# A change to a kernel

A Trainium2 kernel in raw Bass. Each change is traced through the code before it is run; then its result is given, and at the end why.

## The inputs

From the reference program:

~~~python
kernel_name = 'mk_seq_preln_d1_jaxref_r8_98e748'
_drawn_inputs = setup_inputs
def setup_inputs(seed: int=0):
    np.random.seed(seed)
    _w = jnp.asarray
    def _L0_attn_setup():
        import jax, jax.numpy as jnp
        import numpy as np
        FEATS = 128
        HEAD = 16
        HEAD_DIM = FEATS // HEAD
        EPS = 1e-12
        def _l2norm(t):
            n = jnp.sqrt(jnp.sum(t * t, axis=-1, keepdims=True))
            return t / jnp.maximum(n, EPS)
        key = jax.random.key(seed)
        ks = jax.random.split(key, 10)
        s = 0.02
        inp = {'x': jax.random.normal(ks[0], (4, 256, FEATS), dtype=jnp.float32), 'Wq': jax.random.normal(ks[1], (FEATS, FEATS), dtype=jnp.float32) * s, 'bq': jnp.zeros((FEATS,), dtype=jnp.float32), 'Wk': jax.random.normal(ks[2], (FEATS, FEATS), dtype=jnp.float32) * s, 'bk': jnp.zeros((FEATS,), dtype=jnp.float32), 'Wv': jax.random.normal(ks[3], (FEATS, FEATS), dtype=jnp.float32) * s, 'bv': jnp.zeros((FEATS,), dtype=jnp.float32), 'Wo': jax.random.normal(ks[4], (FEATS, FEATS), dtype=jnp.float32) * s, 'bo': jnp.zeros((FEATS,), dtype=jnp.float32), 'm': jnp.full((HEAD,), 0.5, dtype=jnp.float32)}
        return inp
    _L0_attn_in = _L0_attn_setup()
    def _L0_ffn_setup():
        import jax, jax.numpy as jnp
        import numpy as np
        B, S, H, E, K = (4, 256, 128, 8, 2)
        F = 4 * H
        key = jax.random.key(seed)
        ks = jax.random.split(key, 6)
        s_h = 1.0 / np.sqrt(H)
        s_f = 1.0 / np.sqrt(F)
        return {'x': jax.random.normal(ks[0], (B, S, H), dtype=jnp.float32), 'Wg': jax.random.uniform(ks[1], (E, H), minval=-s_h, maxval=s_h, dtype=jnp.float32), 'w1': jax.random.uniform(ks[2], (E, H, F), minval=-s_h, maxval=s_h, dtype=jnp.float32), 'b1': jax.random.uniform(ks[3], (E, F), minval=-s_h, maxval=s_h, dtype=jnp.float32), 'w2': jax.random.uniform(ks[4], (E, F, H), minval=-s_f, maxval=s_f, dtype=jnp.float32), 'b2': jax.random.uniform(ks[5], (E, H), minval=-s_f, maxval=s_f, dtype=jnp.float32)}
    _L0_ffn_in = _L0_ffn_setup()
    _d = {'L0_attn_x': _L0_attn_in['x'], 'L0_attn_Wq': _L0_attn_in['Wq'], 'L0_attn_bq': _L0_attn_in['bq'], 'L0_attn_Wk': _L0_attn_in['Wk'], 'L0_attn_bk': _L0_attn_in['bk'], 'L0_attn_Wv': _L0_attn_in['Wv'], 'L0_attn_bv': _L0_attn_in['bv'], 'L0_attn_Wo': _L0_attn_in['Wo'], 'L0_attn_bo': _L0_attn_in['bo'], 'L0_attn_m': _L0_attn_in['m'], 'L0_ffn_Wg': _L0_ffn_in['Wg'], 'L0_ffn_w1': _L0_ffn_in['w1'], 'L0_ffn_b1': _L0_ffn_in['b1'], 'L0_ffn_w2': _L0_ffn_in['w2'], 'L0_ffn_b2': _L0_ffn_in['b2']}
    _x0 = _d['L0_attn_x']
    _d['L0_attn_x'] = jax.random.normal(jax.random.fold_in(jax.random.key(seed), 1), (16, 256, 128), dtype=_x0.dtype)
    del _x0
    return _d
def setup_inputs(seed=0):
    import zlib
    import numpy as np
    out = dict(_drawn_inputs(seed))
    spreads = {'L0_attn_bq': (0.0, 0.597),
     'L0_attn_bk': (0.0, 0.298),
     'L0_attn_bv': (0.0, 0.297),
     'L0_attn_bo': (0.0, 0.1),
     'L0_attn_m': (0.5, 0.6)}
    factors = {'L0_attn_Wk': 3.393, 'L0_attn_Wv': 3.557, 'L0_ffn_b1': 8.0, 'L0_ffn_b2': 6.768}
    for name, (base, spread) in spreads.items():
        noise = np.random.default_rng([zlib.crc32(name.encode()), seed]).standard_normal(out[name].shape)
        drawn = base * np.exp(spread * noise) if base else spread * noise
        out[name] = jnp.asarray(drawn.astype(out[name].dtype))
    for name, factor in factors.items():
        out[name] = (out[name] * factor).astype(out[name].dtype)
    return out
~~~

## The kernel

This version passes the check below. Parts that the changes do not touch are left out, as marked.

~~~python
from contextlib import ExitStack
import numpy as np
import concourse.bass as bass
from concourse import mybir
P = 128
F32 = mybir.dt.float32
F32R = mybir.dt.float32r
BF16 = mybir.dt.bfloat16
I32 = mybir.dt.int32
ALU = mybir.AluOpType
ACT = mybir.ActivationFunctionType
AX = mybir.AxisListType.X
LN_EPS = 1e-5
L2_EPS = 1e-12
def moe_block(nc, x, Wq, bq, Wk, bk, Wv, bv, Wo, bo, m, Wg, w1, b1, w2, b2, out, xs, ys):
    NB, S, D = x.shape
    HEADS = m.shape[0]
    HD = D // HEADS
    E, _, F = w1.shape
    FC = F // P
    K = 2
    T = NB * S
    NT = T // P
    G = 4
    NG = NT // G
    BG = G * P // S
    TB = S // P
    R = 2
    SLOT = R * P
    REGION = T + SLOT
    ROW = D + 1
    NS = K * T // SLOT + E - 1
    ESH = (E - 1).bit_length()
    U = 8
    NR = (NS + 1) // U
    V = 11
    NREST = NS - E
    SENT_OUT = K * T
    AHEAD = 3
    EARLY = NG - 3
    SCATTERED = 16 * G * K
    CHUNKS = [(0, 1), (1, 2), (2, NG // 2), (NG // 2, NG)]
# ... lines 43 to 46 left out
    with ExitStack() as ctx:
        def sb(name, shape, dt=F32):
            return ctx.enter_context(nc.sbuf_tensor(name, shape, dt))
        def pb(name, shape, dt=F32):
            return ctx.enter_context(nc.psum_tensor(name, shape, dt))
        def sem(name):
            return ctx.enter_context(nc.semaphore(name))
# ... lines 54 to 61 left out
        bob = sb("bob", [1, D + E])
# ... lines 63 to 69 left out
        b1s = sb("b1s", [E * FC, P])
        b1c = sb("b1c", [P, E * FC])
        mcol = sb("mcol", [P, 1])
        ident = sb("ident", [P, P])
        headmask = sb("headmask", [P, P])
        negmean = sb("negmean", [P, P])
        onerow = sb("onerow", [1, P])
        tri = sb("tri", [P, P], BF16)
        ones = sb("ones", [P, P], BF16)
        eps = sb("eps", [P, 1])
        warm = sb("warm", [P, 2])
        enum = sb("enum", [P, G, K, E])
        enumi = sb("enumi", [P, G, K, E], I32)
        regbase = sb("regbase", [P, G, E])
        regbasei = sb("regbasei", [P, G, E], I32)
        dest = sb("dest", [P, NT, K], I32)
        sidx = sb("sidx", [1, NREST])
        sidxi = sb("sidxi", [1, NREST], I32)
# ... lines 88 to 117 left out
        bestall = sb("bestall", [P, NT, E])
        bidx = sb("bidx", [P, G, E], mybir.dt.uint32)
        sel = sb("sel", [P, 2, G, K, E])
        mask = sb("mask", [P, NG, G, E], BF16)
        pos = sb("pos", [P, G, E])
        spos = sb("spos", [P, G, K, E])
        slot = sb("slot", [P, 2, G, K], I32)
        cnt = sb("cnt", [1, E])
        cnti = sb("cnti", [1, E], I32)
# ... lines 127 to 136 left out
        least = sb("least", [1, 2])
        go = sb("go", [1, 2], I32)
        RING = 7 * P
# ... lines 140 to 146 left out
        ptab = sb("ptab", [1, E], I32)
# ... lines 148 to 151 left out
        xt = [ring[:, j * R * ROW:(j + 1) * R * ROW].rearrange("p (a f) -> p a f", a=R) for j in range(V)]
        xTh = sb("xTh", [P, 2, SLOT], F32R)
        xTl = sb("xTl", [P, 2, SLOT], F32R)
        hThl = sb("hThl", [P, 2, 2, FC, SLOT], F32R)
        hTh, hTl = hThl[:, 0], hThl[:, 1]
        hT = w1s[:].rearrange("p e f -> p (e f)")[:, 0:2 * FC * SLOT].rearrange("p (q c t) -> p q c t", q=2, c=FC)
        stage = sb("stage", [P, 2, 2, F], F32R)
# ... lines 159 to 170 left out
        psQ = pb("psQ", [P, 512])
        psKV = pb("psKV", [P, 512])
        psG = pb("psG", [P, 512])
        psO = pb("psO", [P, 1024])
        psXK, psMT = psKV[:, 0:BG * D], psKV[:, BG * D:2 * BG * D]
        psGM = psG[:, 0:BG * (D + E)].rearrange("p (b f) -> p b f", b=BG)
        psPos = psG[:, 320:320 + G * E].rearrange("p (g e) -> p g e", g=G)
        psCnt = psQ[0:1, 64:64 + E]
        psUX = psG[:, 352:352 + G * E].rearrange("p (g e) -> p g e", g=G)
        psO4 = psO[:].rearrange("p (a q) -> p a q", a=2)[:, :, 0:2 * (D + E)].rearrange("p a (b f) -> p a b f", b=2)
        psXT = [psX[:, 0:SLOT], psO[:, 512:512 + SLOT]]
# ... lines 182 to 196 left out
        s_w = sem("s_w")
        s_ws = sem("s_ws")
        s_bo = sem("s_bo")
        s_w2h = sem("s_w2h")
        s_w2l = sem("s_w2l")
        s_st1 = sem("s_st1")
        s_half1 = sem("s_half1")
# ... lines 204 to 239 left out
        s_mask = sem("s_mask")
        s_row = sem("s_row")
        s_psW = sem("s_psW")
        s_b1 = sem("s_b1")
# ... lines 244 to 247 left out
        s_pos = sem("s_pos")
        s_sp = sem("s_sp")
        s_slot = sem("s_slot")
        s_scat = [sem(f"s_scat{i}") for i in range(2)]
        s_go = sem("s_go")
        s_cnt = sem("s_cnt")
        s_tb = sem("s_tb")
        s_ptab = sem("s_ptab")
        s_tab = sem("s_tab")
# ... lines 257 to 281 left out
        def after(eng, s, v):
            if not isinstance(v, int) or v > 0:
                eng.wait_ge(s, v)
        STEPS = range(-2, NG + 4)
        XSTEPS = [c[0] for c in CHUNKS]
        def group(g):
            return 0 <= g < NG
        def chunk(g):
            return [g in range(*c) for c in CHUNKS].index(True)
        def experts(eng, i):
            v = eng.value_load(epack[0:1, i:i + 1], min_val=0, max_val=E ** U - 1)
            return {i * U + j: (v >> (j * ESH)) & (E - 1) for j in range(U) if i * U + j < NS}
        def tiles_of(t, g):
            return t[:, bass.ds(g * G, G)]
        @block.sync
        def _(sp):
            def vector(v):
                return v.rearrange("(a f) -> a f", a=1)
# ... lines 300 to 314 left out
            for c in (2, 3):
                at = slice(CHUNKS[c][0] * BG, CHUNKS[c][1] * BG)
                sp.dma_start(xin_v[:, at], x_v[:, at]).then_inc(s_xin[c], 16)
            sp.dma_start(b1s[:], b1.rearrange("e (c p) -> (e c) p", p=P)).then_inc(s_wb, 16)
            sp.dma_start(w1s[:], w1.rearrange("e d f -> d e f")).then_inc(s_wb, 16)
            sp.dma_start(w2s[:].rearrange("p e (c d) -> p e c d", c=FC),
                         w2.rearrange("e (c p) d -> p e c d", p=P)).then_inc(s_w2, 16)
            sp.dma_start(b2bc[:], b2.partition_broadcast(P)).then_inc(s_b2, 16)
            for p in range(2):
                sp.wait_ge(s_scat[p], (EARLY + 1 - p) // 2 * SCATTERED)
            sp.wait_ge(s_go, 4)
            arrived = [sp.value_load(go[0:1, p:p + 1], min_val=(EARLY + 1 - p) // 2 * SCATTERED, max_val=NG // 2 * SCATTERED)
                       for p in range(2)]
            sp.wait_ge(s_x2, EARLY + 1)
            sp.wait_ge(s_xn, EARLY + 1)
            for p in range(2):
                sp.wait_ge(s_scat[p], arrived[p])
            def load(s, r):
                v = s % V
                after(sp, s_back[v], 16 * R * (s // V))
                sp.dma_start(xt[v], xs[bass.ds(r, SLOT), :].rearrange("(p a) f -> p a f", a=R)).then_inc(s_xt[v], 16)
            for s in range(E):
                load(s, s * REGION)
            sp.wait_ge(s_pad, 16 * 2 * R)
            sp.wait_ge(s_ptab, 1)
            for e in range(E):
                r = sp.value_load(ptab[0:1, e:e + 1], min_val=0, max_val=E * REGION - SLOT)
                sp.dma_start(xs[bass.ds(r, SLOT), :], xs[E * REGION:E * REGION + SLOT, :]).then_inc(s_pad2, 16)
            def region_row(s):
                return sp.value_load(rtab[0:1, s - E:s - E + 1], min_val=0, max_val=E * REGION)
            def weights(s):
                e = sp.value_load(etab[0:1, s - E:s - E + 1], min_val=0, max_val=E - 1)
                sp.wait_ge(s_psH, 2 * (s - 1))
                sp.dma_start(stage_v[:, s % 2:s % 2 + 1], w1hl_v[:, bass.ds(e, 1), :, :]).then_inc(s_stage[s % 2], 16)
# ... lines 349 to 370 left out
        def _(pool):
            pool.memset(ident[:], 0.0)
            pool.memset(negmean[:], -1.0 / D)
            pool.memset(onerow[:], 1.0 / D)
            pool.memset(eps[:], LN_EPS)
            pool.memset(headmask[:], 1.0)
            pool.memset(tri[:], 1.0)
            pool.memset(padrow[:], 0.0)
# ... lines 379 to 390 left out
            pool.affine_select(out=hm, in_=hm, compare_op=ALU.is_ge, fill=0.0, base=0,
                               pattern=[[-HD, HEADS], [0, HD]], channel_multiplier=1).then_inc(s_const, 1)
            pool.wait_ge(s_const, 1)
            pool.affine_select(out=hm, in_=hm, compare_op=ALU.is_ge, fill=0.0, base=HD - 1,
                               pattern=[[HD, HEADS], [0, HD]], channel_multiplier=-1).then_inc(s_const, 1)
            pool.iota(padrow[:, D:ROW].bitcast(I32), pattern=[[0, 1]], base=SENT_OUT,
                      channel_multiplier=0).then_inc(s_zero, 1)
            pool.iota(enumi[:], pattern=[[0, G], [0, K], [1, E]], base=0, channel_multiplier=0)
            pool.iota(regbasei[:], pattern=[[0, G], [REGION, E]], base=0, channel_multiplier=0)
            pool.iota(dest[:], pattern=[[K * S, NB], [K, TB], [1, K]], base=0,
                      channel_multiplier=K * TB)
            pool.iota(sidxi[:], pattern=[[1, NREST]], base=0, channel_multiplier=0).then_inc(s_iota, 1)
            xs_bound = pool.to_reg(E * REGION - 1)
            ys_bound = pool.to_reg(K * T - 1)
# ... lines 405 to 425 left out
        def _(pe):
            def centred(dst, src, bias):
                mm = pe.matmul(dst, negmean[:], src, start=True, stop=bias is None)
                if bias is not None:
                    mm = pe.matmul(dst, onerow[:], bias, start=False, stop=True)
                return mm
# ... lines 432 to 446 left out
            def turn_x(g):
                if group(g):
                    after(pe, s_qT, g - 1)
                    if g == 0:
                        pe.wait_ge(s_ws, 2)
                    pe.wait_ge(s_xn, g + 1)
                    for j in range(G):
                        mm = pe.transpose(psX[:, j * P:(j + 1) * P], xn[:, g % 2, j, :], ident[:])
                    mm.then_inc(s_psX, 1)
            def project(g):
                if group(g):
                    pe.wait_ge(s_xnT, g + 1)
                    if g == 0:
                        pe.wait_ge(s_w, 3)
                    after(pe, s_qk, g)
                    for j in range(G):
                        mm = pe.matmul(psQK[:, j * 2 * D:(j + 1) * 2 * D], xnT[:, j, :], wqk[:], start=True, stop=True)
                    mm.then_inc(s_psQK, 1)
            def share_of_x(g):
                if group(g):
                    pe.wait_ge(s_xnT, g + 1)
                    after(pe, s_gm, g)
                    after(pe, s_pos, g - 1)
                    for j in range(G):
                        mm = pe.matmul(psUX[:, j, :], xnT[:, j, :], wgT[:], start=True, stop=True)
                    mm.then_inc(s_psU, 1)
            def keys_of_x(g):
                if group(g):
                    pe.wait_ge(s_qk, g + 1)
                    after(pe, s_mt, g)
                    for b in range(BG):
                        for t in range(TB):
                            mm = pe.matmul(psXK[:, b * D:(b + 1) * D], xn[:, g % 2, b * TB + t, :],
                                           qk[:, g % 2, b * TB + t, D:2 * D], start=t == 0, stop=t == TB - 1)
                    mm.then_inc(s_psXK, 1)
            def turn_q(g):
                if group(g):
                    pe.wait_ge(s_qk, g + 1)
                    after(pe, s_qT, g)
                    pe.wait_ge(s_xnT, min(g + 2, NG))
                    for j in range(G):
                        mm = pe.transpose(psX[:, j * P:(j + 1) * P], qk[:, g % 2, j, 0:D], ident[:])
                    mm.then_inc(s_psQ, 1)
            def values(g):
                if group(g):
                    pe.wait_ge(s_xk, g + 1)
                    pe.matmul(psMT, wv[:], xk[:], start=True, stop=True).then_inc(s_psMT, 1)
            def out_weights(g):
                if group(g):
                    pe.wait_ge(s_mt, g + 1)
                    pe.wait_ge(s_ux, g + 1)
                    for b in range(BG):
                        mm = pe.matmul(psGM[:, b, :], mt[:, b * D:(b + 1) * D], wog[:], start=True, stop=True)
                    mm.then_inc(s_psGM, 1)
            def attend(g):
                if group(g):
                    after(pe, s_x2, g)
                    if g == 0:
                        pe.wait_ge(s_ws, 4)
                    for a in range(G // 2):
                        pe.matmul(psO4[:, a], onerow[:], bob[:].unsqueeze(1).to_broadcast([1, 2, D + E]),
                                  start=True, stop=False)
                    pe.wait_ge(s_qT, g + 1)
                    pe.wait_ge(s_gm, g + 1)
                    for j in range(G):
                        mm = pe.matmul(psO4[:, j // 2, j % 2, :], qT[:, j, :], gm[:, j // TB, :], start=False, stop=j % 2 == 1)
                    mm.then_inc(s_psO, 1)
            def places(g):
                if group(g):
                    if g == EARLY:
                        pe.wait_ge(s_b1, 1)
                        counts(0, g)
                    after(pe, s_pos, g)
                    pe.wait_ge(s_gm, min(g + 2, NG))
                    for h in range(g):
                        for j in range(G):
                            pe.matmul(psPos, ones[:], mask[:, h, j:j + 1, :].to_broadcast([P, G, E]),
                                      start=h == 0 and j == 0, stop=False)
                    if g == NG - 1:
                        pe.wait_ge(s_go, 1)
                        counts(0, g)
                    pe.wait_ge(s_mask, g + 1)
                    pe.matmul(psPos, tri[:], mask[:, g], start=g == 0, stop=False)
                    for j in range(G - 1):
                        mm = pe.matmul(psPos[:, j + 1:G, :], ones[:], mask[:, g, j:j + 1, :].to_broadcast([P, G - 1 - j, E]),
                                       start=False, stop=j == G - 2)
                    mm.then_inc(s_psPos, 1)
            def counts(lo, hi):
                for h in range(lo, hi):
                    for j in range(G):
                        mm = pe.matmul(psCnt, ones[:, 0:1], mask[:, h, j, :], start=h == 0 and j == 0,
                                       stop=j == G - 1 and (h == NG - 1 or h == EARLY - 1 and hi == EARLY))
                return mm
            def turn_b1():
                pe.wait_ge(s_wb, 16 * 2)
                pe.transpose(psQ[:, 0:E * FC], b1s[:], ident[0:E * FC, 0:E * FC]).then_inc(s_psW, 1)
            def count():
                counts(NG - 1, NG).then_inc(s_cnt, 1)
            def warm_up():
                pe.wait_ge(s_qT, NG)
                for _ in range(12):
                    pe.matmul(psX[:], ones[:], ones[:].unsqueeze(1).to_broadcast([P, G, P]), start=True, stop=True)
            for n in STEPS:
                if n == 2:
                    turn_b1()
                out_weights(n - 1)
                turn_x(n + 1)
                if n - 2 == NG - 1:
                    warm_up()
                places(n - 2)
                if n - 2 == NG - 1:
                    count()
                attend(n - 1)
                share_of_x(n)
                keys_of_x(n)
                project(n + 1)
                turn_q(n)
                values(n)
            pe.wait_ge(s_x2, NG)
            pe.wait_ge(s_b1, 1)
            def turn_in(s):
                q, v = s % 2, s % V
                pe.wait_ge(s_xt[v], (s // V + 1) * 16)
                after(pe, s_xTl, s - 1)
                for a in range(R):
                    mm = pe.transpose(psXT[q][:, a * P:(a + 1) * P], xt[v][:, a, 0:D], ident[:])
                mm.then_inc(s_psXT, 1)
            def up(s):
                q = s % 2
                if s == 1:
                    pe.wait_ge(s_tb, 1)
                if s < E:
                    pe.wait_ge(s_w1l, s + 1)
# ... lines 580 to 625 left out
        def _(act):
# ... lines 627 to 629 left out
            act.wait_ge(s_eb, 3)
            act.activation(mcol[:], mcol[:], ACT.Exp, scale=-float(np.log(S))).then_inc(s_eb, 1)
            def rows(g):
                if group(g):
                    after(act, s_scat[g % 2], g // 2 * SCATTERED)
                    act.wait_ge(s_shift2, g + 1)
                    for j in range(G):
                        t = g * G + j
                        a = act.activation(row[:, g % 2, j, :, 0:D], x2[:, t:t + 1, :].to_broadcast([P, K, D]),
                                           ACT.Identity, bias=shift2[:, t:t + 1], scale=rstd2[:, t:t + 1])
                    a.then_inc(s_row, 1)
            def turned_x(g):
                if group(g):
                    act.wait_ge(s_psX, g + 1)
                    after(act, s_psU, g)
                    act.copy(xnT[:], psX[:].rearrange("p (g t) -> p g t", g=G)).then_inc(s_xnT, 1)
            def deviation_of_x(c):
                at = slice(CHUNKS[c][0] * G, CHUNKS[c][1] * G)
                act.wait_ge(s_var1, c + 1)
                act.activation(std1[:, at], var1[:, at], ACT.Sqrt, bias=eps[:, 0:1], scale=1.0 / D).then_inc(s_std1, 1)
            def deviation_of_x2(g):
                if group(g):
                    act.wait_ge(s_var2, g + 1)
                    act.activation(std2[:], var2[:], ACT.Sqrt, bias=eps[:, 0:1], scale=1.0 / D).then_inc(s_std2, 1)
            def squares(g):
                if group(g):
                    act.wait_ge(s_psQK, g + 1)
                    after(act, s_n2r, g)
                    act.activation(sq[:].rearrange("p a d -> p (a d)"), psQK[:], ACT.Square).then_inc(s_sq, 1)
            def keys(g):
                if group(g):
                    act.wait_ge(s_psXK, g + 1)
                    act.copy(xk[:], psXK).then_inc(s_xk, 1)
            def normalised(g):
                if group(g):
                    act.wait_ge(s_shift1, chunk(g) + 1)
                    for j in range(G):
                        t = g * G + j
                        a = act.activation(xn[:, g % 2, j, :], xin[:, t, :], ACT.Identity,
                                           bias=shift1[:, t:t + 1], scale=rstd1[:, t:t + 1])
                    a.then_inc(s_xn, 1)
            def turned_q(g):
                if group(g):
                    act.wait_ge(s_psQ, g + 1)
                    act.copy(qT[:], psX[:].rearrange("p (g t) -> p g t", g=G)).then_inc(s_qT, 1)
            def norms(g):
                if group(g):
                    act.wait_ge(s_n2, g + 1)
                    act.activation(nrm[:], n2[:], ACT.Sqrt).then_inc(s_nrm, 1)
            def out_weights(g):
                if group(g):
                    act.wait_ge(s_psGM, g + 1)
                    act.copy(gm[:], psGM).then_inc(s_gm, 1)
            def high_w1(e):
                if 0 <= e < E:
                    act.wait_ge(s_wb, 16 * 2)
                    act.copy(w1hl[:, e, 0, :], w1s[:, e, :]).then_inc(s_w1h, 1)
            def high_w2(e):
                if 0 <= e < E:
                    act.wait_ge(s_w2, 16)
                    act.copy(w2p[:, e, :, 0, :], w2s[:, e, :].rearrange("p (c d) -> p c d", c=FC)).then_inc(s_w2h, 1)
            for n in STEPS:
                out_weights(n - 2)
                rows(n - 3)
                turned_x(n)
                keys(n - 1)
                high_w2(n - 2)
# ... lines 697 to 712 left out
            def turned_in(s):
                act.wait_ge(s_psXT, s + 1)
                after(act, s_psH, 2 * (s - 1))
                act.copy(xTh[:, s % 2, :], psXT[s % 2]).then_inc(s_xTh, 1)
# ... lines 717 to 726 left out
            def high(s):
                q = s % 2
                after(act, s_psY, s - 1)
                for i in range(2):
                    act.wait_ge(s_h, 2 * s + i + 1)
                    act.copy(hTh[:, q, 2 * i:2 * i + 2, :], hT[:, q, 2 * i:2 * i + 2, :]).then_inc(s_hTh, 1)
# ... lines 733 to 756 left out
        def _(dve):
# ... lines 758 to 766 left out
            def weights():
                dve.wait_ge(s_pw, 1)
                dve.tensor_copy(wgT[:], psQ[:, 0:E]).then_inc(s_ws, 1)
                dve.wait_ge(s_pw, 2)
                dve.tensor_copy(woT[:], psX[:, 0:D]).then_inc(s_ws, 1)
                dve.wait_ge(s_pw, 3)
                dve.tensor_tensor(wqk[:], psQK[:, 0:2 * D], wqk[:], ALU.add).then_inc(s_w, 1)
                dve.wait_ge(s_pw, 4)
                dve.tensor_tensor(wv[:], psO[:, 0:D], wv[:], ALU.add).then_inc(s_w, 1)
                dve.wait_ge(s_pw, 5)
                dve.tensor_tensor(wgT[:], psG[:, 0:E], wgT[:], ALU.add).then_inc(s_w, 1)
                dve.wait_ge(s_pw, 6)
                dve.wait_ge(s_bo, 32)
                dve.tensor_copy(wog[:, D:D + E], psKV[:, 0:E]).then_inc(s_ws, 1)
                dve.tensor_scalar(bob[0:1, 0:D], bob[0:1, 0:D], float(D), None, ALU.mult)
                dve.tensor_scalar(bob[0:1, D:D + E], psKV[0:1, E:2 * E], float(D), None, ALU.mult).then_inc(s_ws, 1)
                dve.wait_ge(s_eb, 4)
                dve.wait_ge(s_const, 2)
                dve.tensor_scalar(headmask[:], headmask[:], mcol[:, 0:1], None, ALU.mult).then_inc(s_cf, 1)
                dve.wait_ge(s_cf, 2)
                dve.wait_ge(s_ws, 4)
            def stats_of_x(c):
                lo, hi = CHUNKS[c][0] * G, CHUNKS[c][1] * G
                dve.wait_ge(s_xin[c], 16)
                for t in range(lo, hi):
                    b = dve.bn_stats(stats1[:, t, :], xin[:, t, :])
                b.then_inc(s_st1, 1)
# ... lines 794 to 803 left out
            def shift_of_x(c):
                at = slice(CHUNKS[c][0] * G, CHUNKS[c][1] * G)
                dve.wait_ge(s_std1, c + 1)
                dve.reciprocal(rstd1[:, at], std1[:, at]).then_inc(s_rstd1, 1)
                dve.scalar_tensor_tensor(out=mms1[:, at], in0=sv1[:, at, 0], scalar=0.5, in1=std1[:, at],
                                         op0=ALU.mult, op1=ALU.subtract).then_inc(s_rstd1, 1)
                dve.wait_ge(s_rstd1, 2 * c + 2)
                dve.scalar_tensor_tensor(out=shift1[:, at], in0=mms1[:, at], scalar=-1.0, in1=rstd1[:, at],
                                         op0=ALU.mult, op1=ALU.mult).then_inc(s_shift1, 1)
            def stats_of_x2(g):
                if group(g):
                    dve.wait_ge(s_x2, g + 1)
                    for j in range(G):
                        b = dve.bn_stats(stats2[:, j, :], tiles_of(x2, g)[:, j, :])
                    b.then_inc(s_st2, 1)
            def moments(g):
                if group(g):
                    dve.wait_ge(s_st2, g + 1)
                    dve.tensor_tensor(sv2[:], stats2[:, :, 1:3], stats2[:, :, 4:6], ALU.add)
                    dve.tensor_tensor(md2[:], stats2[:, :, 1], stats2[:, :, 4], ALU.subtract).then_inc(s_half2, 1)
            def squared(g):
                if group(g):
                    dve.wait_ge(s_half2, 2 * g + 1)
                    dve.tensor_tensor(md2[:], md2[:], md2[:], ALU.mult).then_inc(s_half2, 1)
            def variance(g):
                if group(g):
                    dve.wait_ge(s_half2, 2 * g + 2)
                    dve.scalar_tensor_tensor(out=var2[:], in0=md2[:], scalar=D / 4.0, in1=sv2[:, :, 1],
                                             op0=ALU.mult, op1=ALU.add).then_inc(s_var2, 1)
            def scale_and_shift(g):
                if group(g):
                    dve.wait_ge(s_std2, g + 1)
                    dve.reciprocal(tiles_of(rstd2, g), std2[:]).then_inc(s_rstd2, 1)
                    dve.wait_ge(s_rstd2, g + 1)
                    dve.scalar_tensor_tensor(out=tiles_of(shift2, g), in0=sv2[:, :, 0], scalar=-0.5, in1=tiles_of(rstd2, g),
                                             op0=ALU.mult, op1=ALU.mult).then_inc(s_shift2, 1)
            def sums_of_squares(g):
                if group(g):
                    dve.wait_ge(s_sq, g + 1)
                    dve.tensor_reduce(n2[:], sq[:], AX, ALU.add).then_inc(s_n2r, 1)
            def bounded(g):
                if group(g):
                    dve.wait_ge(s_n2r, g + 1)
                    dve.tensor_scalar(n2[:], n2[:], L2_EPS * L2_EPS, None, ALU.max).then_inc(s_n2, 1)
            def inverse_norms(g):
                if group(g):
                    dve.wait_ge(s_nrm, g + 1)
                    dve.reciprocal(rn[:], nrm[:]).then_inc(s_rn, 1)
            def unit_qk(g):
                if group(g):
                    dve.wait_ge(s_rn, g + 1)
                    dve.tensor_tensor(qk[:, g % 2].rearrange("p g (h d) -> p (g h) d", d=HD),
                                      psQK[:].rearrange("p (a d) -> p a d", d=HD),
                                      rn[:].unsqueeze(2).to_broadcast([P, G * 2 * HEADS, HD]), ALU.mult).then_inc(s_qk, 1)
            def heads(g):
                if group(g):
                    dve.wait_ge(s_psMT, g + 1)
                    dve.tensor_tensor(mt[:].rearrange("p (b f) -> p b f", b=BG),
                                      psMT.rearrange("p (b f) -> p b f", b=BG),
                                      headmask[:].unsqueeze(1).to_broadcast([P, BG, D]), ALU.mult).then_inc(s_mt, 1)
            def share_of_x(g):
                if group(g):
                    dve.wait_ge(s_psU, g + 1)
                    dve.tensor_tensor(tiles_of(uxall, g), psUX, tiles_of(std1, g).unsqueeze(2).to_broadcast([P, G, E]),
                                      ALU.mult).then_inc(s_ux, 1)
# ... lines 869 to 877 left out
            def largest(g):
                if group(g):
                    dve.wait_ge(s_u, g + 1)
                    for j in range(G):
                        b = dve.max(tiles_of(bestall, g)[:, j, :], u[:, j, :])
                    b.then_inc(s_best, 1)
            def where_largest(g):
                if group(g):
                    dve.wait_ge(s_best, g + 1)
                    for j in range(G):
                        b = dve.max_index(bidx[:, j, :], tiles_of(bestall, g)[:, j, :], u[:, j, :])
                    b.then_inc(s_bidx, 1)
            def chosen(g):
                if group(g):
                    dve.wait_ge(s_bidx, g + 1)
                    dve.tensor_tensor(sel[:, g % 2], enum[:], bidx[:, :, 0:K].unsqueeze(3).to_broadcast([P, G, K, E]),
                                      ALU.is_equal).then_inc(s_sel, 1)
            def either(g):
                if group(g):
                    dve.wait_ge(s_sel, g + 1)
                    dve.tensor_tensor(mask[:, g], sel[:, g % 2, :, 0, :], sel[:, g % 2, :, 1, :], ALU.add).then_inc(s_mask, 1)
            def places(g):
                if group(g):
                    dve.wait_ge(s_psPos, g + 1)
                    if g == EARLY:
                        dve.tensor_reduce(least[0:1, 0:1], psCnt, AX, ALU.min).then_inc(s_go, 1)
                    dve.tensor_tensor(pos[:], psPos, regbase[:], ALU.add).then_inc(s_pos, 1)
                    dve.wait_ge(s_pos, g + 1)
                    dve.tensor_tensor(spos[:], sel[:, g % 2], pos[:].unsqueeze(2).to_broadcast([P, G, K, E]),
                                      ALU.mult).then_inc(s_sp, 1)
                    dve.wait_ge(s_sp, g + 1)
                    after(dve, s_scat[g % 2], g // 2 * SCATTERED)
                    with nc.allow_low_precision(reason="row numbers below 2**24, summed in float32"):
                        dve.tensor_reduce(slot[:, g % 2], spos[:], AX, ALU.add)
                    dve.tensor_copy(row[:, g % 2, :, :, D:ROW].bitcast(I32).rearrange("p g k a -> p g (k a)"),
                                    dest[:, g * G:(g + 1) * G, :]).then_inc(s_slot, 1)
                    if g == EARLY:
                        dve.wait_ge(s_go, 1)
                        dve.tensor_scalar(least[0:1, 1:2], least[0:1, 0:1], float(SLOT), float(SCATTERED),
                                          ALU.is_lt, ALU.mult).then_inc(s_go, 1)
                        dve.wait_ge(s_go, 2)
                        for p in range(2):
                            landed = (EARLY + 1 - p) // 2
                            dve.tensor_scalar(go[0:1, p:p + 1], least[0:1, 1:2], float(NG // 2 - landed),
                                              float(landed * SCATTERED), ALU.mult, ALU.add).then_inc(s_go, 1)
            def turned_b1():
                dve.wait_ge(s_psW, 1)
                dve.tensor_copy(b1c[:], psQ[:, 0:E * FC]).then_inc(s_b1, 1)
            def low_w1(e):
                if 0 <= e < E:
                    dve.wait_ge(s_w1h, e + 1)
                    dve.tensor_tensor(w1hl[:, e, 1, :], w1s[:, e, :], w1hl[:, e, 0, :].bitcast(F32),
                                      ALU.subtract).then_inc(s_w1l, 1)
            def low_w2(e):
                if 0 <= e < E:
                    dve.wait_ge(s_w2h, e + 1)
                    dve.tensor_tensor(w2p[:, e, :, 1, :], w2s[:, e, :].rearrange("p (c d) -> p c d", c=FC),
                                      w2p[:, e, :, 0, :].bitcast(F32), ALU.subtract).then_inc(s_w2l, 1)
            def counted():
                dve.wait_ge(s_cnt, 1)
                dve.scalar_tensor_tensor(out=ptab[:], in0=psCnt, scalar=float(SLOT), in1=regbase[0:1, 0, :],
                                         op0=ALU.max, op1=ALU.add).then_inc(s_ptab, 1)
                dve.tensor_scalar(cnti[:], psCnt, float(SLOT - 1), None, ALU.add).then_inc(s_tb, 1)
                dve.wait_ge(s_tb, 1)
                dve.tensor_scalar(tilesi[:], cnti[:], SLOT.bit_length() - 1, None, ALU.logical_shift_right).then_inc(s_tb, 1)
            def further_tiles():
                dve.wait_ge(s_tb, 2)
                dve.tensor_scalar(tiles[:], tilesi[:], -1.0, 0.0, ALU.add, ALU.max).then_inc(s_tb, 1)
                dve.wait_ge(s_tb, 3)
                dve.tensor_tensor_scan(tend[:], onee[:], tiles[:], 0.0, ALU.mult, ALU.add)
                dve.tensor_scalar(tinc[:], tiles[:], -float(SLOT), float(REGION), ALU.mult, ALU.add).then_inc(s_tb, 1)
            def experts_passed():
                dve.wait_ge(s_tb, 4)
                dve.tensor_tensor(past[:], sidx[:].unsqueeze(2).to_broadcast([1, NREST, E]),
                                  tend[:].unsqueeze(1).to_broadcast([1, NREST, E]), ALU.is_ge).then_inc(s_tb, 1)
            def passed_rows():
                dve.wait_ge(s_tb, 5)
                dve.tensor_reduce(esum[:], past[:], AX, ALU.add)
                dve.tensor_tensor(pinc[:], past[:], tinc[:].unsqueeze(1).to_broadcast([1, NREST, E]),
                                  ALU.mult).then_inc(s_tb, 1)
            def expert_digits():
                dve.wait_ge(s_tb, 6)
                dve.tensor_scalar(etabf[0:1, E:NS], esum[:], float(E - 1), None, ALU.min)
                dve.tensor_reduce(rsum[:], pinc[:], AX, ALU.add).then_inc(s_tb, 1)
# ... lines 962 to 972 left out
            def log_gates():
                dve.tensor_tensor(dlog[:], bestall[:], bestall[:, :, 0:1].to_broadcast([P, NT, E]),
                                  ALU.subtract).then_inc(s_dt, 1)
                dve.wait_ge(s_dt, 1)
                dve.tensor_tensor(dlog[:], dlog[:], rstd2[:].unsqueeze(2).to_broadcast([P, NT, E]),
                                  ALU.mult).then_inc(s_dlog, 1)
            for n in STEPS:
# ... lines 980 to 997 left out
                largest(n - 1)
                stats_of_x2(n - 1)
                moments(n - 1)
                if n == 2:
                    turned_b1()
                squared(n - 1)
                low_w2(n - 2)
                variance(n - 1)
# ... lines 1006 to 1010 left out
            def turned_in(s):
                dve.wait_ge(s_xTh, s + 1)
                dve.tensor_tensor(xTl[:, s % 2, :], psXT[s % 2], xTh[:, s % 2, :].bitcast(F32),
                                  ALU.subtract).then_inc(s_xTl, 1)
            def low(s):
                q = s % 2
                for i in range(2):
                    dve.wait_ge(s_hTh, 2 * s + i + 1)
                    dve.tensor_tensor(hTl[:, q, 2 * i:2 * i + 2, :], hT[:, q, 2 * i:2 * i + 2, :],
                                      hTh[:, q, 2 * i:2 * i + 2, :].bitcast(F32), ALU.subtract).then_inc(s_hTl, 1)
            def result(s, e):
                v = s % V
                both = psY[s % 2].rearrange("p (a d) -> p a d", a=R)
                dve.wait_ge(s_psY, s + 1)
                after(dve, s_back[v], 16 * R * (s // V))
                dve.tensor_tensor(y[v], both[:, :, D:2 * D], b2bc[:, bass.ds(e, 1), :].to_broadcast([P, R, D]),
                                  ALU.add).then_inc(s_yl, 1)
            def result_high(s):
                both = psY[s % 2].rearrange("p (a d) -> p a d", a=R)
                dve.wait_ge(s_yl, s + 1)
                dve.tensor_tensor(y[s % V], both[:, :, 0:D], y[s % V], ALU.add).then_inc(s_y, 1)
            counted()
            dve.wait_ge(s_b2, 16)
            turned_in(0)
            turned_in(1)
# ... lines 1036 to 1066 left out
            def summed(b):
                dve.wait_ge(s_o0, b + 1)
                dve.wait_ge(s_o1, b + 1)
                o = x2[:, b * TB:(b + 1) * TB, :]
                dve.tensor_tensor(o, o, yback[b][:, :, 1, :], ALU.add).then_inc(s_o, 1)
# ... lines 1072 to 1081 left out
NAMES = ["x", "Wq", "bq", "Wk", "bk", "Wv", "bv", "Wo", "bo", "m"]
FFN = ["Wg", "w1", "b1", "w2", "b2"]
def kernel(**inputs):
# ... lines 1085 to 1088 left out
    for name in [f"L0_attn_{n}" for n in NAMES] + [f"L0_ffn_{n}" for n in FFN]:
        a = np.ascontiguousarray(inputs[name])
        arrays[f"in_{name}"] = a
        args.append(nc.dram_tensor(f"in_{name}", a.shape, mybir.dt.from_np(a.dtype), kind="ExternalInput").ap())
    nb, s, d = inputs["L0_attn_x"].shape
    e = inputs["L0_ffn_w1"].shape[0]
    args.append(nc.dram_tensor("out", (nb, s, d), F32, kind="ExternalOutput").ap())
    args.append(nc.dram_tensor("xs", (e * (nb * s + 2 * P) + 2 * P, d + 1), F32).ap())
    args.append(nc.dram_tensor("ys", (2 * nb * s, d), F32).ap())
# ... lines 1098 to 1101 left out
~~~

## The check

Each version is built for the chip and then run in the instruction-level simulator with its race detector on. The run must end, and the outputs must be finite and agree with the reference within bounds. A version can fail by a data race, a semaphore race, a deadlock, NaN or inf, wrong values, a read of memory that it has not written, or a refusal by the build. The simulator fills memory that was never written with NaN and refuses most reads of bytes that still belong to an earlier tile. The race detector takes semaphore waits and drains, with what follows from them, as order. Queue order serves between TensorE's matmuls and transposes, except in the row-tile case below; on another engine it does not order a compute instruction's write after an earlier compute instruction's read, whatever the distance. It also counts as data races, when nothing orders them, two engines on one PSUM bank and 32-partition quadrant, reads included; two matmuls from different row tiles of one tiling mode into one bank and quadrant; and two Pool instructions in which different Q7 cores both read or both write the same 16 partitions, the cores being counted from each operand's start partition. A wait on an engine's compute instruction covers its earlier compute instructions. Most reads of SBUF or PSUM bytes last written under another tensor's name are refused, padding included.

## Change 1, to the kernel above

~~~diff
--- before.py
+++ after.py
@@ -80,8 +80,9 @@
         warm = sb("warm", [P, 2])
         enum = sb("enum", [P, G, K, E])
         enumi = sb("enumi", [P, G, K, E], I32)
-        regbase = sb("regbase", [P, G, E])
-        regbasei = sb("regbasei", [P, G, E], I32)
+        regbase = sb("regbase", [1, E])
+        regbasei = sb("regbasei", [1, E], I32)
+        regrow = sb("regrow", [1, E])
         dest = sb("dest", [P, NT, K], I32)
         sidx = sb("sidx", [1, NREST])
         sidxi = sb("sidxi", [1, NREST], I32)
@@ -118,7 +119,8 @@
         bestall = sb("bestall", [P, NT, E])
         bidx = sb("bidx", [P, G, E], mybir.dt.uint32)
         sel = sb("sel", [P, 2, G, K, E])
-        mask = sb("mask", [P, NG, G, E], BF16)
+        mask = sb("mask", [P, 2, G, E], BF16)
+        base = sb("base", [P, 2, E])
         pos = sb("pos", [P, G, E])
         spos = sb("spos", [P, G, K, E])
         slot = sb("slot", [P, 2, G, K], I32)
@@ -152,6 +154,8 @@
         xt = [ring[:, j * R * ROW:(j + 1) * R * ROW].rearrange("p (a f) -> p a f", a=R) for j in range(V)]
         xTh = sb("xTh", [P, 2, SLOT], F32R)
         xTl = sb("xTl", [P, 2, SLOT], F32R)
+        oner = xTh[0:1, 0, 0:P]
+        bor = xTl[0:1].rearrange("p a b -> p (a b)")[:, 0:2 * (D + E)].rearrange("p (h f) -> p h f", h=2)
         hThl = sb("hThl", [P, 2, 2, FC, SLOT], F32R)
         hTh, hTl = hThl[:, 0], hThl[:, 1]
         hT = w1s[:].rearrange("p e f -> p (e f)")[:, 0:2 * FC * SLOT].rearrange("p (q c t) -> p q c t", q=2, c=FC)
@@ -175,7 +179,7 @@
         psXK, psMT = psKV[:, 0:BG * D], psKV[:, BG * D:2 * BG * D]
         psGM = psG[:, 0:BG * (D + E)].rearrange("p (b f) -> p b f", b=BG)
         psPos = psG[:, 320:320 + G * E].rearrange("p (g e) -> p g e", g=G)
-        psCnt = psQ[0:1, 64:64 + E]
+        psTot = psQ[:, 0:E]
         psUX = psG[:, 352:352 + G * E].rearrange("p (g e) -> p g e", g=G)
         psO4 = psO[:].rearrange("p (a q) -> p a q", a=2)[:, :, 0:2 * (D + E)].rearrange("p a (b f) -> p a b f", b=2)
         psXT = [psX[:, 0:SLOT], psO[:, 512:512 + SLOT]]
@@ -197,6 +201,7 @@
         s_w = sem("s_w")
         s_ws = sem("s_ws")
         s_bo = sem("s_bo")
+        s_bob = sem("s_bob")
         s_w2h = sem("s_w2h")
         s_w2l = sem("s_w2l")
         s_st1 = sem("s_st1")
@@ -250,7 +255,8 @@
         s_slot = sem("s_slot")
         s_scat = [sem(f"s_scat{i}") for i in range(2)]
         s_go = sem("s_go")
-        s_cnt = sem("s_cnt")
+        s_psTot = sem("s_psTot")
+        s_base = sem("s_base")
         s_tb = sem("s_tb")
         s_ptab = sem("s_ptab")
         s_tab = sem("s_tab")
@@ -322,7 +328,7 @@
             sp.dma_start(b2bc[:], b2.partition_broadcast(P)).then_inc(s_b2, 16)
             for p in range(2):
                 sp.wait_ge(s_scat[p], (EARLY + 1 - p) // 2 * SCATTERED)
-            sp.wait_ge(s_go, 4)
+            sp.wait_ge(s_go, 5)
             arrived = [sp.value_load(go[0:1, p:p + 1], min_val=(EARLY + 1 - p) // 2 * SCATTERED, max_val=NG // 2 * SCATTERED)
                        for p in range(2)]
             sp.wait_ge(s_x2, EARLY + 1)
@@ -396,7 +402,7 @@
             pool.iota(padrow[:, D:ROW].bitcast(I32), pattern=[[0, 1]], base=SENT_OUT,
                       channel_multiplier=0).then_inc(s_zero, 1)
             pool.iota(enumi[:], pattern=[[0, G], [0, K], [1, E]], base=0, channel_multiplier=0)
-            pool.iota(regbasei[:], pattern=[[0, G], [REGION, E]], base=0, channel_multiplier=0)
+            pool.iota(regbasei[:], pattern=[[REGION, E]], base=0, channel_multiplier=0)
             pool.iota(dest[:], pattern=[[K * S, NB], [K, TB], [1, K]], base=0,
                       channel_multiplier=K * TB)
             pool.iota(sidxi[:], pattern=[[1, NREST]], base=0, channel_multiplier=0).then_inc(s_iota, 1)
@@ -504,8 +510,9 @@
                     if g == 0:
                         pe.wait_ge(s_ws, 4)
                     for a in range(G // 2):
-                        pe.matmul(psO4[:, a], onerow[:], bob[:].unsqueeze(1).to_broadcast([1, 2, D + E]),
-                                  start=True, stop=False)
+                        for h in range(2):
+                            pe.matmul(psO4[:, a], oner, bor[:, h:h + 1, :].to_broadcast([1, 2, D + E]),
+                                      start=h == 0, stop=False)
                     pe.wait_ge(s_qT, g + 1)
                     pe.wait_ge(s_gm, g + 1)
                     for j in range(G):
@@ -513,49 +520,35 @@
                     mm.then_inc(s_psO, 1)
             def places(g):
                 if group(g):
-                    if g == EARLY:
-                        pe.wait_ge(s_b1, 1)
-                        counts(0, g)
                     after(pe, s_pos, g)
+                    if g == 0:
+                        pe.wait_ge(s_ws, 4)
+                        pe.matmul(psTot, onerow[:], regrow[:], start=True, stop=False).then_inc(s_psTot, 1)
                     pe.wait_ge(s_gm, min(g + 2, NG))
-                    for h in range(g):
-                        for j in range(G):
-                            pe.matmul(psPos, ones[:], mask[:, h, j:j + 1, :].to_broadcast([P, G, E]),
-                                      start=h == 0 and j == 0, stop=False)
-                    if g == NG - 1:
-                        pe.wait_ge(s_go, 1)
-                        counts(0, g)
                     pe.wait_ge(s_mask, g + 1)
-                    pe.matmul(psPos, tri[:], mask[:, g], start=g == 0, stop=False)
+                    pe.matmul(psPos, tri[:], mask[:, g % 2], start=True, stop=False)
                     for j in range(G - 1):
-                        mm = pe.matmul(psPos[:, j + 1:G, :], ones[:], mask[:, g, j:j + 1, :].to_broadcast([P, G - 1 - j, E]),
+                        mm = pe.matmul(psPos[:, j + 1:G, :], ones[:], mask[:, g % 2, j:j + 1, :].to_broadcast([P, G - 1 - j, E]),
                                        start=False, stop=j == G - 2)
                     mm.then_inc(s_psPos, 1)
-            def counts(lo, hi):
-                for h in range(lo, hi):
+                    pe.wait_ge(s_base, g + 1)
                     for j in range(G):
-                        mm = pe.matmul(psCnt, ones[:, 0:1], mask[:, h, j, :], start=h == 0 and j == 0,
-                                       stop=j == G - 1 and (h == NG - 1 or h == EARLY - 1 and hi == EARLY))
-                return mm
+                        mm = pe.matmul(psTot, ones[:], mask[:, g % 2, j, :], start=False, stop=g == NG - 1 and j == G - 1)
+                    mm.then_inc(s_psTot, 1)
             def turn_b1():
                 pe.wait_ge(s_wb, 16 * 2)
-                pe.transpose(psQ[:, 0:E * FC], b1s[:], ident[0:E * FC, 0:E * FC]).then_inc(s_psW, 1)
-            def count():
-                counts(NG - 1, NG).then_inc(s_cnt, 1)
+                pe.transpose(psKV[:, 0:E * FC], b1s[:], ident[0:E * FC, 0:E * FC]).then_inc(s_psW, 1)
             def warm_up():
                 pe.wait_ge(s_qT, NG)
                 for _ in range(12):
                     pe.matmul(psX[:], ones[:], ones[:].unsqueeze(1).to_broadcast([P, G, P]), start=True, stop=True)
             for n in STEPS:
-                if n == 2:
-                    turn_b1()
                 out_weights(n - 1)
                 turn_x(n + 1)
                 if n - 2 == NG - 1:
                     warm_up()
+                    turn_b1()
                 places(n - 2)
-                if n - 2 == NG - 1:
-                    count()
                 attend(n - 1)
                 share_of_x(n)
                 keys_of_x(n)
@@ -638,6 +631,11 @@
                         a = act.activation(row[:, g % 2, j, :, 0:D], x2[:, t:t + 1, :].to_broadcast([P, K, D]),
                                            ACT.Identity, bias=shift2[:, t:t + 1], scale=rstd2[:, t:t + 1])
                     a.then_inc(s_row, 1)
+            def region_ends(g):
+                if group(g):
+                    act.wait_ge(s_psTot, g + 1)
+                    after(act, s_pos, g - 1)
+                    act.copy(base[:, g % 2, :], psTot).then_inc(s_base, 1)
             def turned_x(g):
                 if group(g):
                     act.wait_ge(s_psX, g + 1)
@@ -689,6 +687,7 @@
                     act.wait_ge(s_w2, 16)
                     act.copy(w2p[:, e, :, 0, :], w2s[:, e, :].rearrange("p (c d) -> p c d", c=FC)).then_inc(s_w2h, 1)
             for n in STEPS:
+                region_ends(n - 2)
                 out_weights(n - 2)
                 rows(n - 3)
                 turned_x(n)
@@ -778,8 +777,13 @@
                 dve.wait_ge(s_pw, 6)
                 dve.wait_ge(s_bo, 32)
                 dve.tensor_copy(wog[:, D:D + E], psKV[:, 0:E]).then_inc(s_ws, 1)
-                dve.tensor_scalar(bob[0:1, 0:D], bob[0:1, 0:D], float(D), None, ALU.mult)
-                dve.tensor_scalar(bob[0:1, D:D + E], psKV[0:1, E:2 * E], float(D), None, ALU.mult).then_inc(s_ws, 1)
+                dve.tensor_copy(bob[0:1, D:D + E], psKV[0:1, E:2 * E]).then_inc(s_bob, 1)
+                dve.tensor_scalar(oner, onerow[:], float(D), None, ALU.mult)
+                dve.tensor_scalar(regrow[:], regbase[:], float(D), None, ALU.mult)
+                dve.wait_ge(s_bob, 1)
+                dve.tensor_copy(bor[:, 0, :], bob[:]).then_inc(s_bob, 1)
+                dve.wait_ge(s_bob, 2)
+                dve.tensor_tensor(bor[:, 1, :], bob[:], bor[:, 0, :].bitcast(F32), ALU.subtract).then_inc(s_ws, 1)
                 dve.wait_ge(s_eb, 4)
                 dve.wait_ge(s_const, 2)
                 dve.tensor_scalar(headmask[:], headmask[:], mcol[:, 0:1], None, ALU.mult).then_inc(s_cf, 1)
@@ -895,13 +899,14 @@
             def either(g):
                 if group(g):
                     dve.wait_ge(s_sel, g + 1)
-                    dve.tensor_tensor(mask[:, g], sel[:, g % 2, :, 0, :], sel[:, g % 2, :, 1, :], ALU.add).then_inc(s_mask, 1)
+                    dve.tensor_tensor(mask[:, g % 2], sel[:, g % 2, :, 0, :], sel[:, g % 2, :, 1, :], ALU.add).then_inc(s_mask, 1)
             def places(g):
                 if group(g):
+                    dve.wait_ge(s_base, g + 1)
                     dve.wait_ge(s_psPos, g + 1)
                     if g == EARLY:
-                        dve.tensor_reduce(least[0:1, 0:1], psCnt, AX, ALU.min).then_inc(s_go, 1)
-                    dve.tensor_tensor(pos[:], psPos, regbase[:], ALU.add).then_inc(s_pos, 1)
+                        dve.tensor_tensor(cnt[:], base[0:1, g % 2, :], regbase[:], ALU.subtract).then_inc(s_go, 1)
+                    dve.tensor_tensor(pos[:], psPos, base[:, g % 2:g % 2 + 1, :].to_broadcast([P, G, E]), ALU.add).then_inc(s_pos, 1)
                     dve.wait_ge(s_pos, g + 1)
                     dve.tensor_tensor(spos[:], sel[:, g % 2], pos[:].unsqueeze(2).to_broadcast([P, G, K, E]),
                                       ALU.mult).then_inc(s_sp, 1)
@@ -913,16 +918,18 @@
                                     dest[:, g * G:(g + 1) * G, :]).then_inc(s_slot, 1)
                     if g == EARLY:
                         dve.wait_ge(s_go, 1)
+                        dve.tensor_reduce(least[0:1, 0:1], cnt[:], AX, ALU.min).then_inc(s_go, 1)
+                        dve.wait_ge(s_go, 2)
                         dve.tensor_scalar(least[0:1, 1:2], least[0:1, 0:1], float(SLOT), float(SCATTERED),
                                           ALU.is_lt, ALU.mult).then_inc(s_go, 1)
-                        dve.wait_ge(s_go, 2)
+                        dve.wait_ge(s_go, 3)
                         for p in range(2):
                             landed = (EARLY + 1 - p) // 2
                             dve.tensor_scalar(go[0:1, p:p + 1], least[0:1, 1:2], float(NG // 2 - landed),
                                               float(landed * SCATTERED), ALU.mult, ALU.add).then_inc(s_go, 1)
             def turned_b1():
                 dve.wait_ge(s_psW, 1)
-                dve.tensor_copy(b1c[:], psQ[:, 0:E * FC]).then_inc(s_b1, 1)
+                dve.tensor_copy(b1c[:], psKV[:, 0:E * FC]).then_inc(s_b1, 1)
             def low_w1(e):
                 if 0 <= e < E:
                     dve.wait_ge(s_w1h, e + 1)
@@ -934,10 +941,11 @@
                     dve.tensor_tensor(w2p[:, e, :, 1, :], w2s[:, e, :].rearrange("p (c d) -> p c d", c=FC),
                                       w2p[:, e, :, 0, :].bitcast(F32), ALU.subtract).then_inc(s_w2l, 1)
             def counted():
-                dve.wait_ge(s_cnt, 1)
-                dve.scalar_tensor_tensor(out=ptab[:], in0=psCnt, scalar=float(SLOT), in1=regbase[0:1, 0, :],
-                                         op0=ALU.max, op1=ALU.add).then_inc(s_ptab, 1)
-                dve.tensor_scalar(cnti[:], psCnt, float(SLOT - 1), None, ALU.add).then_inc(s_tb, 1)
+                dve.wait_ge(s_psTot, NG + 1)
+                dve.scalar_tensor_tensor(out=ptab[:], in0=regbase[:], scalar=float(SLOT), in1=psTot[0:1],
+                                         op0=ALU.add, op1=ALU.max).then_inc(s_ptab, 1)
+                dve.scalar_tensor_tensor(out=cnti[:], in0=psTot[0:1], scalar=float(SLOT - 1), in1=regbase[:],
+                                         op0=ALU.add, op1=ALU.subtract).then_inc(s_tb, 1)
                 dve.wait_ge(s_tb, 1)
                 dve.tensor_scalar(tilesi[:], cnti[:], SLOT.bit_length() - 1, None, ALU.logical_shift_right).then_inc(s_tb, 1)
             def further_tiles():
@@ -998,8 +1006,6 @@
                 largest(n - 1)
                 stats_of_x2(n - 1)
                 moments(n - 1)
-                if n == 2:
-                    turned_b1()
                 squared(n - 1)
                 low_w2(n - 2)
                 variance(n - 1)
@@ -1029,6 +1035,7 @@
                 both = psY[s % 2].rearrange("p (a d) -> p a d", a=R)
                 dve.wait_ge(s_yl, s + 1)
                 dve.tensor_tensor(y[s % V], both[:, :, 0:D], y[s % V], ALU.add).then_inc(s_y, 1)
+            turned_b1()
             counted()
             dve.wait_ge(s_b2, 16)
             turned_in(0)
~~~

### Trace

1. Diff in order.
 - `regbase`, `regbasei` shrink to [1, E]; new `regrow` [1, E].
 - `mask` goes from NG slots to 2; new `base` [P, 2, E].
 - `oner` and `bor` are new views of `xTh` and `xTl` (F32R).
 - `psCnt` becomes `psTot = psQ[:, 0:E]`.
 - Semaphores: `s_bob`, `s_psTot`, `s_base` added, `s_cnt` dropped; SP waits `s_go` 5, was 4.
 - The `regbasei` iota becomes [[REGION, E]].
 - PE `attend`: the bias is two F32R matmuls. PE `places`: running total in psTot. `turn_b1` moves to psKV, after `warm_up`.
 - ACT: new `region_ends`, called first in each step.
 - DVE: `weights`, `either`, `places`, `counted` rewritten; `turned_b1` moves after the loop.

2. Sizes. T = 16·256 = 4096, NT = 32, G = 4, NG = 8, EARLY = 5, E = 8, D = 128. STEPS is range(-2, 12). `bor` takes 2·136 = 272 of the 512 elements in `xTl[0:1]`; `oner` takes 128. Both fit. SBUF shrinks: `mask` loses 6·4·8·2 = 384 bytes per partition, `base` adds 64.

3. `weights` on DVE. `bob[0:1, D:D + E]` is copied with `s_bob` 1, and the copy into `bor` half 0 waits for 1. The subtract waits for 2 and increments `s_ws`, the fourth increment. `oner` and `regrow` precede that subtract, and PE waits `s_ws` 4 before either use, so they are covered. `regrow` reads `regbase`, whose conversion is in lines left out; no verdict rests on it. The arithmetic: `onerow` is 1/D and `regrow` is D·regbase, so psTot starts at regbase on every partition; `oner` is D/D = 1. Values agree.

4. Are the views overwritten early? `xTh` is next written by ACT `turned_in`, after `s_psXT`, whose PE transposes follow `pe.wait_ge(s_x2, NG)` and all `attend` matmuls. Closed.

5. `attend`: the half h = 0 matmul has start=True, h = 1 accumulates, then the qT·gm matmuls accumulate with stop on j odd. Same bank and columns in PE order, so the group holds.

6. psTot bank. psQ formerly also held b1's transpose; that is now in psKV. ACT reads psTot after `s_psTot` g+1, and PE writes the next totals only after `pe.wait_ge(s_base, g + 1)`. The open accumulation in psQ has no other start=True among the printed lines of the loop.

7. psKV at `turn_b1` (n = 9). The last psXK read is covered by `values(7)` waiting `s_xk` 8, the last psMT read by `out_weights(7)` waiting `s_mt` 8. DVE reads after `s_psW`, and PE then waits `s_b1` 1 after the loop. No conflict there.

8. `mask` with two slots: can `either(g)` overwrite slot g%2 while PE totals for g-2 still read it? The logits of group g need `share_of_x(g)`, where DVE waits `s_psU` g+1. PE issues that at step g after `places(g-2)`, and the Trainium skill's TensorE page says MATMULs start and complete in program order. The old reads are finished.

9. `base` slot reuse: `region_ends(g)` waits `s_pos` g-1, which is DVE's read in `places(g-2)`. At EARLY, `cnt` reads base[5%2] before that `s_pos` increment. `s_go` now counts 1 (cnt), 2 (min), 3 (is_lt), 4 and 5 (go), matching SP's 5.

10. Cross-engine loop order. ACT step n begins
 `region_ends(n - 2)` then `out_weights(n - 2)`.
 PE step n runs `out_weights(n - 1)`, `turn_x(n + 1)`, `places(n - 2)`, and so on. PE `places(g)` holds, in order: `after(pe, s_pos, g)`; for g = 0 the regrow matmul (`s_psTot` = 1); `pe.wait_ge(s_gm, min(g + 2, NG))`; `s_mask`; psPos matmuls; `s_base` g+1; total matmuls with `s_psTot` + 1.
 By hand, n = 2: PE emits `s_psTot` = 1 and then waits `s_gm` ≥ 2. ACT `region_ends(0)` at n = 2 waits `s_psTot` 1: met, `s_base` = 1. ACT `out_weights(0)` gives `s_gm` = 1.

11. Who brings `s_gm` to 2? Only ACT's `act.copy(gm[:], psGM).then_inc(s_gm, 1)`, once per group. Group 1's copy is `out_weights(1)`, at ACT n = 3, and PE already issued its matmuls at step 2 ahead of `places(0)`. At ACT n = 3 the first call is `region_ends(1)`, which waits `s_psTot` ≥ 2.

12. Who brings `s_psTot` to 2? Only the total matmuls at the end of PE `places(0)`, which sit behind `s_gm` ≥ 2 in the same PE queue. So PE waits for ACT's `out_weights(1)`, ACT is stopped before it in `region_ends(1)`, and that waits for PE's later matmul.

13. Can anything break the ring? The ACT queue is strict FIFO, so `out_weights(1)` cannot pass the wait. PE waits hold back later PE matmuls. `min(0 + 2, 8)` is 2, not 1. The old code had the same `s_gm` wait, but ACT then had no wait on the end of `places(0)` before `out_weights(1)`. The ring closes with the new call placed ahead of `out_weights`. The left-out ACT lines 697–712 follow these calls in the loop body or come after it; they cannot precede `out_weights(1)` within step 3, and an item in steps up to 2 would not copy group 1's `gm`.

14. Remaining places: `counted` computes max(regbase + SLOT, total) for ptab and total + SLOT - 1 - regbase for cnti. Both equal the old formulas, and each has only one PSUM input. DVE would wait `s_psTot` 9 = NG + 1, the count of increments. These lines are consistent but never reached.

15. Weighing. No certain fault precedes the third ACT group step; the candidate races at `mask`, `base` and psQ close by the waits named. The ring between PE's `s_gm` ≥ 2 and ACT's `s_psTot` ≥ 2 holds on every schedule, before any output. The forecast is a deadlock in the early steps.

Verdict before the run: it deadlocks (chance of passing: 3 in 100).

### Result

The version deadlocked.

~~~text
DeadlockException: Deadlock detected!
simulate(): machine quiescent with 23 timeline(s) still parked — deadlock:
  Core 0: PE waits for ACT, ACT waits for PE.
  Core 0: PE is stuck at I-1587 (Matmult, kernel.py:519): s_gm (Sem151) is 0 and must be >= 1. ACT I-4428 (TensorCopy, kernel.py:680) would add 1, but comes 1 instruction after I-4426, where ACT is stuck; 7 more instructions would add to it.
  Core 0: ACT is stuck at I-4426 (TensorCopy, kernel.py:638): s_psTot (Sem175) is 0 and must be >= 1. PE I-1629 (Matmult, kernel.py:526) would add 1, but comes 33 instructions after I-1587, where PE is stuck; 8 more instructions would add to it.
  Core 0: SP is stuck at I-75 (EventSemaphore, just before kernel.py:332): s_scat0 (Sem172) is 0 and must be >= 384. PL I-1315 (DMACopy, kernel.py:418) would add 16, but comes 1 instruction after I-1314, where PL is stuck; 31 more instructions would add 
~~~

## Trying a fix

Steps 10 to 13 blame the right call but name a later ring. PE stands at line 519, in `attend(0)` of its step 1, wanting `s_gm` 1. ACT adds it in `out_weights(0)` of its step 2, but is held just before, in `region_ends(0)` at line 638, wanting `s_psTot` 1. That comes from the seed at line 526, in PE's `places(0)` of step 2, behind `attend(0)`. The added line `region_ends(n - 2)` sets it off. Swapping the two calls is too little: the seed also follows `project(2)`, which wants `s_xnT` 3 from ACT's later `turned_x(2)`. `region_ends(g)` has to follow `out_weights(g + 1)`, for which `places(g)` waits anyway, so it belongs at `n - 3`. The SP line, cut off, shows SP parked on `s_scat0` behind the stuck Pool.

~~~diff
--- before.py
+++ after.py
@@ -688,6 +688,6 @@
                     act.copy(w2p[:, e, :, 0, :], w2s[:, e, :].rearrange("p (c d) -> p c d", c=FC)).then_inc(s_w2h, 1)
             for n in STEPS:
-                region_ends(n - 2)
                 out_weights(n - 2)
+                region_ends(n - 3)
                 rows(n - 3)
                 turned_x(n)
~~~

Now `s_gm` never waits for a total of the same or a later step. For g > 0, `s_psTot` g+1 precedes the PE `out_weights(g + 1)` that ACT has just consumed; for g = 0 only `turn_x(3)` and the seed come between. STEPS still reaches `region_ends(7)` at n = 10, and the reuse of `base` keeps its `s_pos` wait. What remains is a fault beyond the old stop, such as in left-out DVE order or in the late psKV and psQ reads. Chance of passing: 85 in 100.

The patched version stopped with an error in the simulator.

~~~text
RuntimeError: Attempt to read from psum tensor psQ but that data is in the middle of an accumulation group. 
~~~

### A second try, on top of the first

The deadlock is gone, and a fault that it hid now shows. The message says that `psQ` is read in the middle of an accumulation group. The seed opens `psTot` with `stop=False`, and only the last total of group NG - 1 carries a stop, yet `act.copy(base[:, g % 2, :], psTot)` reads once per group, first right after the seed. The old `counts` put a stop before its EARLY read. One repair is to close the bank before every read and still carry the running total. Closing alone would leave later totals to accumulate into a closed group. So the seed becomes a whole group, and each later total opens its own with `ident` times `base`, the total that ACT has just copied, and stops at j == G - 1.

~~~diff
--- before.py
+++ after.py
@@ -524,5 +524,5 @@
                     if g == 0:
                         pe.wait_ge(s_ws, 4)
-                        pe.matmul(psTot, onerow[:], regrow[:], start=True, stop=False).then_inc(s_psTot, 1)
+                        pe.matmul(psTot, onerow[:], regrow[:], start=True, stop=True).then_inc(s_psTot, 1)
                     pe.wait_ge(s_gm, min(g + 2, NG))
                     pe.wait_ge(s_mask, g + 1)
@@ -533,6 +533,7 @@
                     mm.then_inc(s_psPos, 1)
                     pe.wait_ge(s_base, g + 1)
+                    pe.matmul(psTot, ident[:], base[:, g % 2, :], start=True, stop=False)
                     for j in range(G):
-                        mm = pe.matmul(psTot, ones[:], mask[:, g % 2, j, :], start=False, stop=g == NG - 1 and j == G - 1)
+                        mm = pe.matmul(psTot, ones[:], mask[:, g % 2, j, :], start=False, stop=j == G - 1)
                     mm.then_inc(s_psTot, 1)
             def turn_b1():
~~~

Each `psTot` read now follows a stop, and the increments of `s_psTot` stay at nine. Totals below 2**24 go through the identity product unchanged. PE reads `base` after `s_base`, and `region_ends(g + 2)` overwrites that slot only after `s_psTot` g+3, which follows the PE read. ACT has finished with psQ before `start=True` clears its bits. The main risk left is a later fault that no run has reached, in the post-loop use of `psTot` or `b1c`. Chance of passing: 84 in 100.

The patched version passed the check.

The run confirms both patches together; the second hunk-set was not tried without the first, and the patched version was not run on a chip. The ring is gone, and no read of `psTot` falls in an open group any more. The second patch meets a rule of the simulator only, since `s_psTot` and `s_base` already ordered that read for a chip. In the first try, "has to follow `out_weights(g + 1)`" is too strict: `region_ends(g)` reads the seed or the total of `places(g - 1)`, and neither waits for that copy. That `turn_x(3)` gets its `s_qT` and `s_xn` ahead of `region_ends(0)` depends on left-out ACT lines, so it rests on the run. Together the patches give up part of one running accumulation: each group now reloads `base` through `ident`, and `region_ends` comes a step later. "Closing alone" was not run; by the Trainium skill's PSUM page the stop flag changes nothing on hardware.

## Why change 1 failed

An in-order queue's wait must not stand before an increment that the awaited instruction needs first. The Trainium skill gives ACT as strict FIFO and an unsatisfiable set of waits as a hang, so a chip would hang too. Before the change, ACT had no such wait. Second, the simulator refuses a PSUM read inside an open group; hardware, by the PSUM page, allows it when synchronised.

The trace in hindsight. Partly by a wrong ring. Steps 12 and 13 named the misplaced `region_ends` call and the two semaphores, but the stop came earlier.

Step 10: "PE emits `s_psTot` = 1 and then waits `s_gm` ≥ 2" and "met, `s_base` = 1" are false: PE is still in `attend(0)` at n = 1, and `s_psTot` is 0. "gives `s_gm` = 1" does not happen either.
Step 11: "PE already issued its matmuls at step 2" is false; PE never left n = 1.
Step 12: "PE waits for ACT's `out_weights(1)`, ACT is stopped before it in `region_ends(1)`" is false; both stop one group earlier.
Step 15: "No certain fault precedes the third ACT group step" is false; the first active `region_ends` stops. Its ring at counts of 2 is not the one that any schedule reaches.

The ring of steps 11 to 13 would stand behind the first; the patched version lacks it.

Step 6 saw "The open accumulation in psQ" and ordered ACT's read by semaphores, but did not ask whether the group was closed at that read. The second run refused it. The race that step 8 closes was not reached by the first run; the patched version ran with it under the detector and passed.

To carry over. When a new cross-engine wait is put into a software-pipelined in-order queue, list for the first trip and for the later ones what the other engine must pass before its increment, from the step before too, and check that nothing it waits for sits behind the new wait. For a running total in PSUM, check also that each read falls after a stop, which the simulator asks even of a synchronised read.
